# A change to a kernel

A Trainium2 kernel in raw Bass. Each change is traced through the code before it is run; then its result is given, and at the end why.

## The inputs

From the reference program:

~~~python
kernel_name = 'mk_metaformer_d1_conv_nchw512_c7bd1d'
~~~

The reference program's inputs, by name, type and shape:

~~~text
x: float32 [8, 512, 32, 32]
L0_conv_Wq: float32 [512, 512]
L0_conv_bq: float32 [512]
L0_conv_Wk: float32 [512, 512]
L0_conv_bk: float32 [512]
L0_conv_Wv: float32 [512, 512]
L0_conv_bv: float32 [512]
L0_conv_Wo: float32 [512, 512]
L0_conv_bo: float32 [512]
L0_ffn_Wa: float32 [3, 160, 160]
L0_ffn_ba: float32 [3, 160]
L0_ffn_Ws: float32 [3, 160, 160]
L0_ffn_bs: float32 [3, 160]
~~~

## The kernel

This version passes the check below. Parts that the changes do not touch are left out, as marked.

~~~python
from contextlib import ExitStack
import concourse.bass as bass
from concourse import mybir
ALU = mybir.AluOpType
ACT = mybir.ActivationFunctionType
AX = mybir.AxisListType
F32 = mybir.dt.float32
F32R = mybir.dt.float32r
P = 128
N_IMG, C, HW = 8, 512, 1024
HEADS = 8
D = C // HEADS
CT = C // P
ST = HW // P
NCH = HW // 512
STEPS = HEADS * ST
GE = 160
TAIL = GE - P
SEL = 112
NF = 32
ROUND = 12582912.0
QSCALE = 1.0 / 8.0
PER = {
    "f_x": 64, "f_wv": 32, "f_wqk0": 16, "f_wqk1": 16, "f_tok": 8, "f_copy": 8, "f_stat": 8, "f_aggr": 8, "f_var": 7, "f_std": 1,
    "f_norm": 8, "f_back": 8, "f_hi": 8, "f_lo": 8, "f_v": 8, "f_vhi": 8, "f_vlo": 8, "f_qk": 4, "f_qk_hi": 4, "f_qk_lo": 4,
    "f_kdup0": 16, "f_kdup1": 16,
    "a_w0": 48, "a_w1": 48, "a_scores": 64, "a_max": 64, "a_exp": 64, "a_recip": 64, "a_norm": 64, "a_tr": 128,
    "a_hi": 128, "a_lo": 128, "a_pv": 16, "a_obot": 16, "a_o": 16, "a_proj": 12, "a_proj_out": 12, "a_proj_hi": 12,
    "a_proj_lo": 12, "a_qk": 768,
    "b_wo": 32, "b_x0": 16, "b_x1": 16, "b_x2": 16, "b_x3": 16, "b_bias": 8, "b_ohi": 4, "b_olo": 4, "b_y": 8, "b_res": 8,
    "b_tok": 8, "b_copy": 8, "b_stat": 8, "b_aggr": 8, "b_var": 7, "b_std": 1, "b_sel": 1, "b_scale": 8, "b_feat": 1, "b_ft": 4,
    "b_ftc": 4, "b_l0": 12, "b_h1hi": 12, "b_h1lo": 12, "b_l1": 8, "b_h2top": 4, "b_h2sum": 4, "b_h2hi": 8, "b_h2lo": 8, "b_l2": 4, "b_yf": 4,
    "b_yt": 1, "b_add": 1, "b_back": 8, "b_out": 8, "b_store": 32,
}
def f32(ap):
    return ap.bitcast(F32)
def build(nc, x, wqk, bqk, wv, wo, bv, bo_rep, w0, w0mask, w1, w2, ident_d, ramp_d, iota_d, out):
    ctx = ExitStack()
    with ctx:
        def sb(name, shape, dt=F32, c=ctx):
            return c.enter_context(nc.sbuf_tensor(name, shape, dt))
        def ps(name, shape, c, dt=F32):
            return c.enter_context(nc.psum_tensor(name, shape, dt))
        def sem(name):
            return ctx.enter_context(nc.semaphore(name))
        wqk_s = nc.dram_tensor("wqk_split", (HEADS, P, 2, CT * P), F32, kind="Internal").ap()
        wv_s = nc.dram_tensor("wv_split", (P, 2, CT * C), F32, kind="Internal").ap()
        wo_s = nc.dram_tensor("wo_split", (P, 2, CT * C), F32, kind="Internal").ap()
        ident = sb("ident", [P, P])
        b_qk = sb("b_qk", [P, HEADS])
        b_v = sb("b_v", [P, HEADS])
        bo_all = sb("bo_all", [P, C])
        ramp = sb("ramp", [P, 16])
        iota = sb("iota", [P, 16])
        W0 = sb("W0", [NF, 3, P], F32R)
        W1H = sb("W1H", [P, 3, P], F32R)
        W1L = sb("W1L", [P, 3, P], F32R)
        W1T = sb("W1T", [P, 3, 2, D], F32R)
        W2S = sb("W2S", [P, 2, P], F32R)
        OT = sb("OT", [P, CT, HW])
        S = {n: sem(n) for n in [*PER, "b_vec"]}
        at_XH = nc.sbuf_base
        XH = sb("XH", [P, CT, HW], F32R)
        WO = nc.alloc_sbuf_tensor_at("WO", [P, 2, CT, C], F32R, offset=at_XH)
        at_XL = nc.sbuf_base
        XL = sb("XL", [P, CT, HW], F32R)
        X = nc.alloc_sbuf_tensor_at("X", [P, CT, HW], F32, offset=at_XL)
        at_VS = nc.sbuf_base
        VS = sb("VS", [P, ST, HEADS, 2 * D], F32R)
        QS = [sb(f"QS{i}", [P, HW], F32R) for i in range(2)]
        KHL = [sb(f"KHL{i}", [P, 2, HW], F32R) for i in range(2)]
        at_WQ = nc.sbuf_base
        WQ = [sb(f"WQ{i}", [P, 2, CT, P], F32R) for i in range(2)]
        WV = [z[:, :, :].rearrange("p a (b n) -> p (a b) n", n=C) for z in KHL]
        end_VS = at_VS + (ST - 2) * HEADS * 2 * D * 4
        XT = [nc.alloc_sbuf_tensor_at(f"XT{n}", [P, C], F32, offset=at_WQ + n * C * 4 if n < 4 else end_VS + (n - 4) * C * 4)
              for n in range(ST)]
        M = {
# ... lines 79 to 88 left out
        M["mask"] = sb("mask", [P, ST, 2])
# ... lines 90 to 101 left out
        base = nc.sbuf_base
        KB = 1024
        for n, name, shape, dt in ((0, "PH0", [P, ST, 512], F32R), (16 * KB, "PL0", [P, ST, 512], F32R),
                                   (32 * KB, "PH1", [P, ST, 512], F32R), (48 * KB, "PL1", [P, ST, 512], F32R),
                                   (0, "OH", [P, CT, HW], F32R), (16 * KB, "OL", [P, CT, HW], F32R),
                                   (0, "H1H0", [P, 3, 512], F32R), (6 * KB, "H1H1", [P, 3, 512], F32R),
                                   (12 * KB, "H1L0", [P, 3, 512], F32R), (18 * KB, "H1L1", [P, 3, 512], F32R),
                                   (24 * KB, "H2H", [P, 512], F32R), (26 * KB, "H2L", [P, 512], F32R),
                                   (28 * KB, "H2T", [P, 512], F32R),
                                   (68 * KB, "HTOP", [D, 512], F32), (70 * KB, "HSUM", [D, 512], F32),
                                   (32 * KB, "X1", [P, CT, HW], F32), (48 * KB, "FT", [NF, 2 * HW], F32R),
                                   (56 * KB, "YF", [8, 2 * HW], F32),
                                   (64 * KB, "PR0", [P, HW], F32), (68 * KB, "PR1", [P, HW], F32),
                                   (72 * KB, "OB0", [D, 512], F32), (74 * KB, "OB1", [D, 512], F32),
                                   (72 * KB, "F", [P, ST, 2, NF], F32), (74 * KB, "EQ", [P, ST, 2, 16], F32),
                                   (75 * KB, "Y8", [P, 2 * ST, 8], F32), (75 * KB + 512, "Y4", [P, 2, ST, 4], F32),
                                   (75 * KB + 768, "YS", [P, ST, 2, 2], F32), (75 * KB + 896, "YR", [P, ST, 2], F32),
                                   (75 * KB + 960, "CY", [P, ST], F32),
                                   (76 * KB, "HL", [P, 2, 512], F32R), (80 * KB, "QK", [P, 512], F32),
                                   (76 * KB, "XN", [P, ST, SEL], F32), (76 * KB + 3584, "G", [P, ST, 2, 5], F32),
                                   (80 * KB, "above", [P, ST, 64], F32), (82 * KB, "idx", [P, ST, 2, 2], F32),
                                   (82 * KB + 128, "tmp16", [P, 4 * ST], F32),
                                   (82 * KB + 256, "XNR", [P, ST, 2], F32R), (82 * KB + 320, "XNL", [P, ST, 2], F32),
                                   (0, "raw", [P, HEADS * CT * P], F32), (16 * KB, "hl", [P, 2, HEADS * CT * P], F32R),
                                   (48 * KB, "rawv", [P, CT, C], F32), (56 * KB, "rawo", [P, CT, C], F32),
                                   (48 * KB, "woh", [P, CT, C], F32R), (0, "wol", [P, CT, C], F32R),
                                   (64 * KB, "w0r", [NF, 3 * P], F32), (65 * KB + 512, "w0h", [NF, 3 * P], F32R),
                                   (67 * KB, "w0l", [NF, 3 * P], F32), (68 * KB + 512, "w1r", [P, 3 * 2 * P], F32),
                                   (71 * KB + 512, "w2r", [P, 2, P - 4], F32), (72 * KB + 512, "w0m", [NF, 2], F32)):
            M[name] = nc.alloc_sbuf_tensor_at(name, shape, dt, offset=base + n)
        for n in ("PH", "PL", "H1H", "H1L", "PR", "OB"):
            M[n] = [M[n + "0"], M[n + "1"]]
        w2r = M["w2r"]
        setup = {
            "ident": (M["ident"][:, :], ident_d), "wv": (M["rawv"][:, :, :].rearrange("p k n -> p (k n)"), wv),
            "wqk": (M["raw"][:, :], wqk), "wo": (M["rawo"][:, :, :].rearrange("p k n -> p (k n)"), wo),
            "small": [(b_qk[:, :], bqk), (b_v[D:P, :], bv), (bo_all[:, :], bo_rep), (ramp[:, :], ramp_d),
                      (iota[:, :], iota_d), (M["w0r"][:, :], w0), (M["w0m"][:, :], w0mask), (M["w1r"][:, :], w1),
                      (w2r[:, 0, :], w2[:, 0, :]), (w2r[0:D, 1, :], w2[0:D, 1, :]), (w2r[D:P, 1, :], w2[0:D, 1, :])],
        }
        B = {}
        for layout in ((("pS0", 2), ("pS1", 2), ("pT0", 1), ("pT1", 1), ("pJ", 1), ("pO", 1)),
                       (("pt0", 1), ("pt1", 1), ("pt2", 1), ("po0", 1), ("spare", 1), ("po1", 1), ("pa0", 1), ("pa1", 1)),
                       (("ph0", 1), ("ph1", 1), ("ph2", 1), ("pv0", 1), ("py", 1), ("pv1", 1))):
            with ExitStack() as banks:
                for n, k in layout:
                    B[n] = ps(n, [P, 512 * k], banks)
        order = schedule()
        with nc.Block() as block:
            @block.sync
            def _(sp):
                sync_program(sp, S, dram, setup, M)
            @block.tensor
            def _(pe):
                tensor_program(pe, order, S, M, B)
            @block.scalar
            def _(act):
                scalar_program(act, order, S, M, B)
            @block.vector
            def _(dve):
                vector_program(dve, order, S, M, B)
            @block.gpsimd
            def _(pool):
                gpsimd_program(pool, order, S, M, B)
def schedule():
# ... lines 167 to 173 left out
    last = """E64 H0 E65 E66 E67 H1 O0 O1 H2 O2 O3 E68 O4 H3 O5 O6 O7 U0 U1 U2 U3 S10 S15 U4 U5 U6 U7 S11 S12 S13 S20 S25
# ... lines 175 to 182 left out
def halves(ap, k):
    return ap.rearrange("p (a b) -> p a b", b=P)[:, :, k * D:(k + 1) * D]
def split_qk(dve, bank, QSb, KHb, KLb, bias, n):
    cs = slice(n * 512, (n + 1) * 512)
    dve.scalar_tensor_tensor(out=QSb[D:P, cs], in0=bank[0:D, :], scalar=bias[0:D, :], in1=f32(QSb[0:D, cs]),
                             op0=ALU.add, op1=ALU.subtract)
    return dve.scalar_tensor_tensor(out=KLb[D:P, cs], in0=bank[D:P, :], scalar=bias[D:P, :],
                                    in1=f32(KHb[D:P, cs]), op0=ALU.add, op1=ALU.subtract)
def part(n):
    return slice(0, ST) if n < 10 else slice((n // 10 - 1) * 4, n // 10 * 4)
def at(name, img, n):
    return img * PER[name] + n
def projection(g):
    if 3 <= g <= 8 and g != 6 or g == 9:
        k = g - 3 if g < 6 else g - 4
        return (2, k // 3, 4 * (k % 3), 4 * (k % 3) + 4)
    head, r = (g + 6) // ST + 1, (g + 6) % ST
    return (head, r // 4) + ((0, 2), (2, 5), (5, 10), (10, 12))[r % 4] if g >= 10 and head < HEADS else None
def copying(g):
    if g in (6, 10):
        return (2, g // 10)
    head, r = (g + 2) // ST + 1, (g + 2) % ST
    return (head, r // 4) if g >= 14 and r % 4 == 0 and head < HEADS else None
def sync_program(sp, S, dram, setup, M):
    KHL, WQ, WV, HL, QS = (M[k] for k in ("KHL", "WQ", "WV", "HL", "QS"))
    def wait(name, img, n):
        sp.wait_ge(S[name], at(name, img, n))
    def weights(h, name):
        sp.dma_start(f32(WQ[h % 2][:, :, :, :].rearrange("p a k n -> p a (k n)")), dram["wqk"][h]).then_inc(S[name], 16)
    def heads_0_and_1(j):
        for h in range(2):
            wait("f_qk_lo", j, NCH * (h + 1))
            sp.dma_start(f32(KHL[h][0:D, :, :]), f32(KHL[h][D:P, :, :])).then_inc(S[f"f_kdup{h}"], 16)
            weights(h + 2, f"a_w{h}")
    def store(i):
        for n in range(NCH):
            wait("b_out", i, 4 * (n + 1))
            cs = slice(n * 512, (n + 1) * 512)
            sp.dma_start(dram["out"][i, :, :, cs], M["X1"][:, :, cs]).then_inc(S["b_store"], 16)
# ... lines 222 to 226 left out
    for dst, src in setup["small"]:
        sp.dma_start(dst, src).then_inc(S["small_in"], 16)
    sp.dma_start(*setup["wo"]).then_inc(S["wo_in"], 16)
    sp.wait_ge(S["w_lo"], 1)
    for k in range(2):
# ... lines 232 to 245 left out
    for i in range(N_IMG):
# ... lines 247 to 272 left out
        for t in range(CT):
            sp.dma_start(M["X1"][:, t, :], dram["x"][i, :, t, :]).then_inc(S[f"b_x{t}"], 16)
        if i + 1 < N_IMG:
            wait("f_back", i + 1, 4)
# ... lines 277 to 281 left out
def gpsimd_program(pool, order, S, M, B):
    PR, HL, QK, X1, XT = (M[k] for k in ("PR", "HL", "QK", "X1", "XT"))
    def wait(name, img, n):
        pool.wait_ge(S[name], at(name, img, n))
    for kind, img, g in order:
        if kind == "A" and 0 <= g < STEPS:
            wait("a_recip", img, g + 1)
            pool.tensor_scalar(PR[g % 2][:, :], PR[g % 2][:, :], M["rinv"][:, g:g + 1], 1.0, ALU.mult, ALU.mult)\
                .then_inc(S["a_norm"], 1)
            if g >= 1 and copying(g - 1):
                h, n = copying(g - 1)
                wait("a_proj_hi", img, NCH * (h - 2) + n + 1)
                pool.tensor_tensor(HL[:, 1, :], QK[:, :], f32(HL[:, 0, :]), ALU.subtract).then_inc(S["a_proj_lo"], 1)
        elif kind == "H" and g == 0:
            if img == 0:
                pool.wait_ge(S["small_in"], 16 * 11)
            for t in range(CT):
                wait(f"b_x{t}", img, 16)
                for half in range(NCH):
                    xs = X1[:, t, half * 512:(half + 1) * 512]
                    pool.tensor_tensor(xs, xs, M["bo_all"][:, :], ALU.add).then_inc(S["b_bias"], 1)
        elif kind == "N":
            wait("f_var", img, 7)
            for s in range(ST):
                pool.tensor_scalar(XT[s][:, :], XT[s][:, :], M["f_r"][:, s:s + 1], M["f_nb"][:, s:s + 1], ALU.mult, ALU.add)\
                    .then_inc(S["f_norm"], 1)
        elif kind == "F" and (g == 0 or g == 2 and img == N_IMG - 1):
            wait("b_feat", img, 1 + g // 2)
            for s in range(ST) if img < N_IMG - 1 else range(2 * g, 2 * g + 4):
                tile = X1[:, :, s * P:(s + 1) * P]
                pool.tensor_scalar(tile, tile, M["r1"][:, s:s + 1], M["b_nb"][:, s:s + 1], ALU.mult, ALU.add)\
                    .then_inc(S["b_scale"], 1)
def tensor_program(pe, order, S, M, B):
    X, XT, XH, XL, OH, OL, WO, WV, VS, QS, KHL, WQ, PR, PH, PL, X1 = (M[k] for k in (
        "X", "XT", "XH", "XL", "OH", "OL", "WO", "WV", "VS", "QS", "KHL", "WQ", "PR", "PH", "PL", "X1"))
    ident, W0, W1H, W1L, W1T, W2S, H1H, H1L, H2H, H2L, H2T, FT, YF = (M[k] for k in (
        "ident", "W0", "W1H", "W1L", "W1T", "W2S", "H1H", "H1L", "H2H", "H2L", "H2T", "FT", "YF"))
    pS, pT, pt, po, pa, ph, pv = ([B[f"{n}{k}"] for k in range(c)] for n, c in (
        ("pS", 2), ("pT", 2), ("pt", 3), ("po", 2), ("pa", 2), ("ph", 3), ("pv", 2)))
    pJ, pO, py = (B[n] for n in ("pJ", "pO", "py"))
    pq = [pv[0], pv[1], pv[0], pa[1]]
    def wait(name, img, n):
        pe.wait_ge(S[name], at(name, img, n))
    def qk_passes(bank, W, chunk, first, last):
        passes = [(w, xx, k) for w, xx in ((0, XH), (1, XH), (0, XL)) for k in range(CT)]
        for n in range(first, last):
            w, xx, k = passes[n]
            mm = pe.matmul(bank[:, :], W[:, w, k, :], xx[:, k, chunk * 512:(chunk + 1) * 512],
                           start=(n == 0), stop=(n == len(passes) - 1))
        return mm
    def scores(i, g):
# ... lines 333 to 346 left out
        for n in range(NCH):
            cs = slice(n * 512, (n + 1) * 512)
            pe.matmul(pS[g % 2][:, cs], q, KHL[h % 2][:, 0, cs], start=True, stop=False)
            mm = pe.matmul(pS[g % 2][:, cs], q, KHL[h % 2][:, 1, cs], start=False, stop=True)
        mm.then_inc(S["a_scores"], 1)
    def turn(i, g):
        wait("a_norm", i, g + 1)
        for half in range(2):
            if g >= 1:
                wait("a_lo", i, 2 * (g - 1) + half + 1)
            elif half == 0 and i > 0:
                wait("b_yf", i - 1, 4)
            for k in range(4):
                kb = 4 * half + k
                mm = pe.transpose(pT[half][:, k * P:(k + 1) * P], PR[g % 2][:, kb * P:(kb + 1) * P], ident[:, :])
            mm.then_inc(S["a_tr"], 1)
    def values(i, ck, first, last):
        h = ck // 2
        if first == 0:
# ... lines 366 to 376 left out
        if last == ST:
            mm.then_inc(S["a_pv"], 1)
    def project(i, h, chunk, first, last):
        if first == 0:
            wait(f"a_w{h % 2}", i, 16 * (h // 2))
            if 2 * (h - 2) + chunk > 0:
                wait("a_proj_out", i, 2 * (h - 2) + chunk)
            elif i > 0:
                wait("b_out", i - 1, ST - 1)
        mm = qk_passes(pJ, WQ[h % 2], chunk, first, last)
        if last == 12:
            mm.then_inc(S["a_proj"], 1)
    def attend(i, g):
        if g >= 0 and g + 2 < STEPS:
# ... lines 391 to 401 left out
    def layer(i, l, q):
        if l == 0:
            wait("b_ftc", i, q + 1)
            if q == 0 and i == 0:
                pe.wait_ge(S["small"], 4)
            if q == 0 and i + 1 < N_IMG:
                wait("f_lo", i + 1, ST)
            for m in range(3):
                if q >= 1:
                    wait("b_h1lo", i, 3 * (q - 1) + m + 1)
                pe.matmul(ph[m][:, :], W0[:, m, :], FT[:, q * 512:(q + 1) * 512], start=True, stop=True)\
                  .then_inc(S["b_l0"], 1)
        elif l == 1:
            if q == 0:
                wait("b_ftc", i, 4 if i < N_IMG - 1 else 2)
            else:
                wait("b_h2sum", i, q)
            rows = [P, P, 2 * TAIL + 2]
            for k, K in enumerate(rows):
                wait("b_h1lo", i, 3 * q + k + 1)
                w = W1T[0:K, k, :, :].rearrange("p a b -> p (a b)")
                pe.matmul(pa[1][:, :], w, H1H[q % 2][0:K, k, :], start=(k == 0), stop=False)
                mm = pe.matmul(pa[1][:, :], w, H1L[q % 2][0:K, k, :], start=False, stop=(k == 2))
            mm.then_inc(S["b_l1"], 1)
            if q >= 1:
                wait("b_h2lo", i, 2 * q)
            for k, K in enumerate(rows):
                pe.matmul(pa[0][:, :], W1H[0:K, k, :], H1H[q % 2][0:K, k, :], start=(k == 0), stop=False)
                pe.matmul(pa[0][:, :], W1L[0:K, k, :], H1H[q % 2][0:K, k, :], start=False, stop=False)
                mm = pe.matmul(pa[0][:, :], W1H[0:K, k, :], H1L[q % 2][0:K, k, :], start=False, stop=(k == 2))
            mm.then_inc(S["b_l1"], 1)
        else:
            wait("b_h2lo", i, 2 * (q + 1))
            if q >= 1:
                wait("b_yf", i, q)
            pe.matmul(py[:, :], W2S[:, 1, :], H2T[:, :], start=True, stop=False)
            pe.matmul(py[:, :], W2S[:, 0, :], H2H[:, :], start=False, stop=False)
            pe.matmul(py[:, :], W2S[:, 0, :], H2L[:, :], start=False, stop=True).then_inc(S["b_l2"], 1)
    for kind, i, n in order:
        if kind == "A":
# ... lines 442 to 444 left out
        elif kind == "T":
            if n == 0:
                wait("f_x", i, 16 * CT)
                if i == 0:
                    pe.wait_ge(S["ident_in"], 16)
                if i > 0:
                    wait("a_exp", i - 1, STEPS)
            if n >= 3:
                wait("f_copy", i, n - 2)
            for t in range(CT):
                e = 2 * (n % CT) + n // CT
                mm = pe.transpose(pt[n % 3][:, t * P:(t + 1) * P],
                                  X[:, t, :].rearrange("p (m e) -> p e m", e=2 * CT)[:, e, :], ident[:, :])
            mm.then_inc(S["f_tok"], 1)
        elif kind == "B":
            wait("f_norm", i, n + 1)
            if n >= 3:
                wait("f_lo", i, n - 2)
            for t in range(CT):
                mm = pe.transpose(pt[n % 3][:, t * P:(t + 1) * P], XT[n][:, t * P:(t + 1) * P], ident[:, :])
            mm.then_inc(S["f_back"], 1)
        elif kind == "V":
            if n == 0 and i == 0:
                pe.wait_ge(S["w_lo"], 1)
            if n == 0 and i > 0:
                wait("f_wv", i - 1, 32)
# ... lines 471 to 477 left out
            for m, (z, w, k) in enumerate(passes):
                mm = pe.matmul(pv[n % 2][:, :], z[:, k, n * P:(n + 1) * P], WV[w][:, k, :],
                               start=(m == 0), stop=(m == len(passes) - 1))
            mm.then_inc(S["f_v"], 1)
        elif kind == "Q":
            h, chunk = divmod(n, NCH)
# ... lines 484 to 491 left out
        elif kind == "O":
            t, half = divmod(n, NCH)
            if n == 0:
                wait("b_wo", i, 32)
                wait("a_exp", i, STEPS)
            if n == 1:
                wait("a_lo", i, 2 * STEPS)
            if half == 0:
                wait("b_olo", i, t + 1)
# ... lines 501 to 503 left out
            for m, (z, w, k) in enumerate(passes):
                rows = z[:, k, t * 2 * P:(t + 1) * 2 * P].rearrange("p (c two) -> p c two", two=2)[:, :, half]
                mm = pe.matmul(po[n % 2][:, :], rows, WO[:, w, k, :], start=(m == 0), stop=(m == 11))
            mm.then_inc(S["b_y"], 1)
        elif kind == "U":
            if n < 2:
                wait("b_res", i, 7 if n < ST // 2 else 8)
                wait(*(("a_proj_out", i, 12), ("a_o", i, 16))[n])
            else:
                wait("b_copy", i, n - 1)
            if n == ST // 2:
                wait("b_res", i, 8)
            for t in range(CT):
                mm = pe.transpose(pa[n % 2][:, t * P:(t + 1) * P], X1[:, t, n * P:(n + 1) * P], ident[:, :])
            mm.then_inc(S["b_tok"], 1)
        elif kind == "F":
            if n == 0:
                wait("b_feat", i, 1)
                wait("b_copy", i, ST)
            if n == 2 and i == N_IMG - 1:
                wait("b_feat", i, 2)
                wait("b_res", i, 8)
            if n >= 2:
                wait("b_ftc", i, n - 1)
            bank = (pv if n >= 2 and i == N_IMG - 1 else pa)[n % 2]
            for k in range(4):
                nib, s = n % 2, n // 2 * 4 + k
                mm = pe.transpose(bank[0:NF, k * P:(k + 1) * P], M["F"][:, s, nib, :], ident[:, :])
            mm.then_inc(S["b_ft"], 1)
        elif kind == "L":
            layer(i, n // 10, n % 10)
        elif kind == "Y":
            if n < 10:
                wait("b_yf", i, 4)
                wait("b_h2lo", i, 8)
            else:
                wait("b_yf", i, n // 5)
                wait("b_ftc", i, 4)
            if n == 20:
                wait("b_out", i, 3)
            for j in range(2 * ST) if n < 10 else range(n // 10 * 8 - 8, n // 10 * 8):
                mm = pe.transpose((pa if n < 10 else pv)[0][:, 8 * j:8 * j + 8], YF[:, j * P:(j + 1) * P], ident[0:8, 0:8])
            mm.then_inc(S["b_yt"], 1)
        elif kind == "R":
            if n == 0:
# ... lines 549 to 551 left out
            if n == 1:
                if i + 1 < N_IMG:
                    wait("f_qk_lo", i + 1, 4)
                else:
                    wait("b_ftc", i, 4)
            if n >= 2:
                wait("b_out", i, n - 1)
            bank = (pa if i < N_IMG - 1 else pv)[n % 2]
            for t in range(CT):
                mm = pe.transpose(bank[:, t * P:(t + 1) * P], X1[:, t, n * P:(n + 1) * P], ident[:, :])
            mm.then_inc(S["b_back"], 1)
def scalar_program(act, order, S, M, B):
    XT, XH, OH, OT, VS, QS, KHL, PR, PH, OB, X1, HL, QK, WV = (M[k] for k in (
        "XT", "XH", "OH", "OT", "VS", "QS", "KHL", "PR", "PH", "OB", "X1", "HL", "QK", "WV"))
    b_qk, b_v, nmax, rsum = (M[k] for k in ("b_qk", "b_v", "nmax", "rsum"))
    pS, pT, pt, pa, ph, pv = ([B[f"{n}{k}"] for k in range(c)] for n, c in (
        ("pS", 2), ("pT", 2), ("pt", 3), ("pa", 2), ("ph", 3), ("pv", 2)))
    pJ, pO, py = (B[n] for n in ("pJ", "pO", "py"))
    pq = [pv[0], pv[1], pv[0], pa[1]]
    def wait(name, img, n):
        act.wait_ge(S[name], at(name, img, n))
    def exp(i, g):
        wait("a_max", i, g + 1)
        if g >= 2:
            wait("a_tr", i, 2 * (g - 1))
        elif g == 1 and i > 0:
            wait("b_h2lo", i - 1, 8)
        elif g == 0 and i == 0:
            act.wait_ge(S["small"], 4)
        act.activation(PR[g % 2][:, :], pS[g % 2][:, :], ACT.Exp, bias=nmax[:, g:g + 1],
                       accum_out=rsum[:, g:g + 1]).then_inc(S["a_exp"], 1)
    def attend(i, g):
# ... lines 584 to 602 left out
        if g < STEPS:
# ... lines 604 to 611 left out
            for half in range(2):
                wait("a_tr", i, 2 * g + half + 1)
                act.activation(PH[ck % 2][:, 4 * half:4 * half + 4, (g % 4) * P:(g % 4 + 1) * P],
                               pT[half][:, :].rearrange("p (k n) -> p k n", k=4), ACT.Copy).then_inc(S["a_hi"], 1)
        if copying(g):
            wait("a_proj_out", i, k + 1)
            if k > 0:
                wait("a_qk", i, 64 * k)
            act.activation(HL[:, 0, :], QK[:, :], ACT.Copy).then_inc(S["a_proj_hi"], 1)
    def setup(n):
        if n == 0:
            act.wait_ge(S["wv_in"], 16)
            act.activation(WV[0], M["rawv"][:, :, :], ACT.Copy).then_inc(S["w_hi"], 1)
        elif n < 3:
            if n == 1:
                act.wait_ge(S["wqk_in"], 16)
            act.activation(halves(M["hl"][:, 0, :], n - 1), halves(M["raw"][:, :], n - 1), ACT.Copy,
                           scale=QSCALE if n == 1 else 1.0).then_inc(S["w_hi"], 1)
        elif n == 3:
            act.wait_ge(S["wo_in"], 16)
            act.wait_ge(S["w_lo"], 1)
            act.activation(M["woh"][:, :, :], M["rawo"][:, :, :], ACT.Copy).then_inc(S["w_hi"], 1)
        elif n == 5:
            w1m = M["w1r"][:, :].rearrange("p (k m n) -> p k m n", k=3, m=2)
            act.wait_ge(S["small_in"], 16 * 11)
            act.activation(M["w0h"][:, :], M["w0r"][:, :], ACT.Copy).then_inc(S["w_hi"], 1)
            act.activation(M["W1H"][:, :, :], w1m[:, :, 0, :], ACT.Copy).then_inc(S["w_hi"], 1)
            act.activation(M["W1T"][:, :, 0, :], w1m[:, :, 1, 0:D], ACT.Copy).then_inc(S["w_hi"], 1)
            act.activation(M["W2S"][:, :, 0:4], M["w2r"][:, :, 0:4], ACT.Copy).then_inc(S["w_hi"], 1)
    for kind, i, n in order:
        if kind == "A":
            attend(i, n)
        elif kind == "W":
            setup(n)
        elif kind == "H":
# ... lines 647 to 649 left out
            wait("a_o", i, 4 * (n + 1))
            act.activation(OH[:, :, rows], OT[:, :, rows], ACT.Copy).then_inc(S["b_ohi"], 1)
        elif kind == "T":
            wait("f_tok", i, n + 1)
            act.activation(XT[n][:, :], pt[n % 3][:, :], ACT.Copy).then_inc(S["f_copy"], 1)
        elif kind == "N":
            wait("f_var", i, 1)
# ... lines 657 to 665 left out
        elif kind == "Q":
            h, chunk = divmod(n, NCH)
            cs = slice(chunk * 512, (chunk + 1) * 512)
            if n == 0 and i == 0:
                act.wait_ge(S["wv_out"], 32)
                act.wait_ge(S["small"], 1)
            wait("f_qk", i, n + 1)
            act.activation(QS[h][0:D, cs], pq[n][0:D, :], ACT.Identity, bias=b_qk[0:D, h:h + 1])
            act.activation(KHL[h][D:P, 0, cs], pq[n][D:P, :], ACT.Identity, bias=b_qk[D:P, h:h + 1])\
               .then_inc(S["f_qk_hi"], 1)
        elif kind == "U":
            wait("b_tok", i, n + 1)
            act.activation(X1[:, :, n * P:(n + 1) * P], pa[n % 2][:, :].rearrange("p (t n) -> p t n", t=CT), ACT.Copy)\
               .then_inc(S["b_copy"], 1)
        elif kind == "S" and n % 10 == 0:
            sl = part(n)
            wait("b_var", i, 8 if n == 20 else 1)
            act.activation(M["b_std"][:, sl], M["b_ev"][:, sl], ACT.Sqrt).then_inc(S["b_std"], 1)
        elif kind == "F":
            wait("b_ft", i, n + 1)
            bank = (pv if n >= 2 and i == N_IMG - 1 else pa)[n % 2]
            act.activation(M["FT"][:, n * 512:(n + 1) * 512], bank[0:NF, :], ACT.Copy).then_inc(S["b_ftc"], 1)
        elif kind == "L" and n < 10:
            for m in range(3):
                wait("b_l0", i, 3 * n + m + 1)
                if n >= 2 and m == 0:
                    wait("b_l1", i, 2 * (n - 1))
                act.activation(M["H1H"][n % 2][:, m, :], ph[m][:, :], ACT.Relu).then_inc(S["b_h1hi"], 1)
        elif kind == "L" and n < 20:
            q = n % 10
            wait("b_l1", i, 2 * q + 1)
            if q >= 1:
                wait("b_h2sum", i, q)
            act.activation(M["HTOP"][:, :], pa[1][D:P, :], ACT.Copy).then_inc(S["b_h2top"], 1)
            wait("b_h2sum", i, q + 1)
            if q >= 1:
                wait("b_l2", i, q)
            act.activation(M["H2T"][0:D, :], M["HSUM"][:, :], ACT.Relu).then_inc(S["b_h2hi"], 1)
            wait("b_l1", i, 2 * q + 2)
            act.activation(M["H2H"][:, :], pa[0][:, :], ACT.Relu).then_inc(S["b_h2hi"], 1)
        elif kind == "L":
            q = n % 10
            wait("b_l2", i, q + 1)
            act.activation(M["YF"][:, q * 512:(q + 1) * 512], py[0:8, :], ACT.Copy).then_inc(S["b_yf"], 1)
        elif kind == "R":
            wait("b_back", i, n + 1)
# ... lines 712 to 714 left out
def vector_program(dve, order, S, M, B):
    XT, XH, XL, OH, OL, OT, VS, QS, KHL, PR, PH, PL, OB, X1 = (M[k] for k in (
        "XT", "XH", "XL", "OH", "OL", "OT", "VS", "QS", "KHL", "PR", "PH", "PL", "OB", "X1"))
    pS, pT, pt, po, pa, ph, pv = ([B[f"{n}{k}"] for k in range(c)] for n, c in (
        ("pS", 2), ("pT", 2), ("pt", 3), ("po", 2), ("pa", 2), ("ph", 3), ("pv", 2)))
    pO = B["pO"]
    nmax, rsum, rinv, b_qk = (M[k] for k in ("nmax", "rsum", "rinv", "b_qk"))
    def wait(name, img, n):
        dve.wait_ge(S[name], at(name, img, n))
    def rowmax(i, g):
        wait("a_scores", i, g + 1)
        dve.tensor_reduce(nmax[:, g:g + 1], pS[g % 2][:, :], AX.X, ALU.max, negate=True).then_inc(S["a_max"], 1)
    def recip(i, g):
        wait("a_exp", i, g + 1)
        dve.reciprocal(rinv[:, g:g + 1], rsum[:, g:g + 1]).then_inc(S["a_recip"], 1)
# ... lines 730 to 757 left out
    def statistics(i, p, eps, n=0):
        sl = part(n)
        ev, stats, mv = M[p + "_ev"][:, sl], M[p + "_stats"], M[p + "_mv"]
        wait(p + "_stat", i, sl.stop)
        for s in range(sl.start, sl.stop):
            dve.bn_aggr(mv[:, s, :], stats[:, s, :]).then_inc(S[p + "_aggr"], 1)
        wait(p + "_aggr", i, sl.stop)
        dve.tensor_scalar(ev, mv[:, sl, 1], eps, None, ALU.add).then_inc(S[p + "_var"], 1)
    def scales(i, p, n=0):
        sl = part(n)
        ev, std, r, tmp, nb = (M[f"{p}_{k}"][:, sl] for k in ("ev", "std", "r", "tmp", "nb"))
        mv = M[p + "_mv"]
        if p == "b" and n != 25:
            wait("a_qk", i, PER["a_qk"])
            dve.memset(M["F"][:, :, :, :], 0.0)
            dve.memset(M["G"][:, :, :, :], 1.0)
        base = 7 if n == 25 else 0
        wait(p + "_std", i, 2 if n == 25 else 1)
        dve.reciprocal(r, std).then_inc(S[p + "_var"], 1)
        wait(p + "_var", i, base + 2)
        dve.tensor_tensor(tmp, r, r, ALU.mult).then_inc(S[p + "_var"], 1)
        wait(p + "_var", i, base + 3)
        dve.tensor_tensor(tmp, tmp, ev, ALU.mult).then_inc(S[p + "_var"], 1)
        wait(p + "_var", i, base + 4)
        dve.tensor_scalar(tmp, tmp, -0.5, 1.5, ALU.mult, ALU.add).then_inc(S[p + "_var"], 1)
        wait(p + "_var", i, base + 5)
        dve.tensor_tensor(r, r, tmp, ALU.mult).then_inc(S[p + "_var"], 1)
        wait(p + "_var", i, base + 6)
        dve.scalar_tensor_tensor(out=nb, in0=mv[:, sl, 0], scalar=-1.0, in1=r, op0=ALU.mult, op1=ALU.mult)\
           .then_inc(S[p + "_var"], 1)
        wait(p + "_var", i, base + 7)
    count = [0]
    def step(ins):
        ins.then_inc(S["b_vec"], 1)
        count[0] += 1
        dve.wait_ge(S["b_vec"], count[0])
    r, nb, XN, above, idx, cmp3, mask, mtmp, active, tmp16, XNR, XNL, G, F, Y8, Y4, YS, YR, EQ, CY = (M[k] for k in (
        "b_r", "b_nb", "XN", "above", "idx", "cmp3", "mask", "mtmp", "active", "tmp16", "XNR", "XNL", "G", "F",
        "Y8", "Y4", "YS", "YR", "EQ", "CY"))
    def select(i, n):
        sl = part(n)
        for s in range(sl.start, sl.stop):
            last = dve.tensor_scalar(XN[:, s, :], X1[:, 0, s * P:s * P + SEL], r[:, s:s + 1], nb[:, s:s + 1],
                                     ALU.mult, ALU.add)
        last.then_inc(S["b_sel"], 1)
        wait("b_sel", i, 2 if n > 20 else 1)
    def nibbles(i, n):
        sl = part(n)
        rows = sl.stop - sl.start
        group = above[:, sl, :].rearrange("p s (g k) -> p (s g) k", k=16)
        step(dve.tensor_scalar(above[:, sl, :], XN[:, sl, 16:80], 0.5, None, ALU.is_gt))
        step(dve.tensor_tensor(group, group, M["ramp"][:, :].unsqueeze(1).to_broadcast([P, rows * 4, 16]),
                               ALU.mult))
        flat = idx[:, sl, :, :].rearrange("p s a b -> p (s a b)")
        step(dve.tensor_reduce(flat, group, AX.X, ALU.max))
        tmp = tmp16[:, 4 * sl.start:4 * sl.stop]
        step(dve.tensor_scalar(tmp, flat, -1.0, 16.0, ALU.mult, ALU.add))
        step(dve.scalar_tensor_tensor(out=flat, in0=flat, scalar=0.5, in1=tmp, op0=ALU.is_gt, op1=ALU.mult))
    def features(i, n):
        sl = part(n)
        rows = sl.stop - sl.start
# ... lines 819 to 821 left out
        dve.tensor_copy(XNR[:, sl, :], XN[:, sl, 105:107])
        step(dve.tensor_scalar(mtmp[:, sl, 1], cmp3[:, sl, 1], -1.0, 1.0, ALU.mult, ALU.add))
        step(dve.tensor_tensor(mask[:, sl, 1], mtmp[:, sl, 0], mtmp[:, sl, 1], ALU.mult))
        dve.tensor_tensor(active[:, sl], mask[:, sl, 0], mask[:, sl, 1], ALU.add)
        dve.tensor_tensor(XNL[:, sl, :], XN[:, sl, 105:107], f32(XNR[:, sl, :]), ALU.subtract)
        for nib in range(2):
            dve.tensor_copy(G[:, sl, nib, 0:2], idx[:, sl, :, nib])
            last = dve.tensor_copy(G[:, sl, nib, 2:4], f32(XNR[:, sl, :]))
        step(last)
        for net in range(2):
            mk = mask[:, sl, net:net + 1]
            for nib in range(2):
                for base in (5 * net, 10 + 5 * net):
                    dve.tensor_tensor(F[:, sl, nib, base:base + 5], G[:, sl, nib, :],
                                      mk.to_broadcast([P, rows, 5]), ALU.mult)
                for base in (20 + 2 * net, 24 + 2 * net):
                    last = dve.tensor_tensor(F[:, sl, nib, base:base + 2], XNL[:, sl, :],
                                             mk.to_broadcast([P, rows, 2]), ALU.mult)
        last.then_inc(S["b_feat"], 1)
    def results(i, n):
        sl = part(n)
        rows = sl.stop - sl.start
        bank = pa[0] if n < 10 else pv[0]
        js = slice(2 * sl.start, 2 * sl.stop)
        wait("b_yt", i, 2 if n > 20 else 1)
        step(dve.tensor_copy(Y8[:, js, :].rearrange("p j k -> p (j k)"), bank[:, 8 * js.start:8 * js.stop]))
        for half in range(sl.start // 4, sl.stop // 4):
            y8 = Y8[:, 8 * half:8 * half + 8, :].rearrange("p (b s) k -> p b s k", b=2)
            last = dve.tensor_tensor(Y4[:, :, 4 * half:4 * half + 4, :], y8[:, :, :, 0:4], y8[:, :, :, 4:8], ALU.add)
        step(last)
        for nib in range(2):
            for v in range(2):
                y = Y4[:, nib, sl, 2 * v:2 * v + 2]
                last = dve.tensor_tensor(y, y, mask[:, sl, :], ALU.mult)
        step(last)
        for nib in range(2):
            y = Y4[:, nib, sl, :].rearrange("p s (v e) -> p s v e", e=2)
            last = dve.tensor_tensor(YS[:, sl, nib, :], y[:, :, :, 0], y[:, :, :, 1], ALU.add)
        step(last)
        yr = YR[:, sl, :]
        step(dve.tensor_scalar(yr, YS[:, sl, :, 0], -1.0, 16.0, ALU.max, ALU.min))
        step(dve.tensor_scalar(yr, yr, ROUND, None, ALU.add))
        step(dve.tensor_scalar(yr, yr, ROUND, None, ALU.subtract))
        step(dve.tensor_scalar(yr, yr, 0.0, 15.0, ALU.max, ALU.min))
        step(dve.scalar_tensor_tensor(out=yr, in0=yr, scalar=1.0, in1=active[:, sl].unsqueeze(2).to_broadcast([P, rows, 2]),
                                      op0=ALU.add, op1=ALU.mult))
        step(dve.tensor_scalar(yr, yr, -1.0, None, ALU.add))
        dve.tensor_scalar(CY[:, sl], YS[:, sl, 1, 1], 0.5, None, ALU.is_gt)
        for nib in range(2):
            last = dve.tensor_tensor(EQ[:, sl, nib, :], M["iota"][:, :].unsqueeze(1).to_broadcast([P, rows, 16]),
                                     YR[:, sl, nib:nib + 1].to_broadcast([P, rows, 16]), ALU.is_equal)
        step(last)
        wait("b_scale", i, sl.stop)
        wide = X1[:, 1, :].rearrange("p (s n) -> p s n", n=P)[:, sl, :]
        dve.scalar_tensor_tensor(out=wide[:, :, 0:32], in0=EQ[:, sl, :, :].rearrange("p s n k -> p s (n k)"),
                                 scalar=2.0, in1=wide[:, :, 0:32], op0=ALU.mult, op1=ALU.add)
        dve.tensor_tensor(wide[:, :, 32], wide[:, :, 32], CY[:, sl], ALU.add).then_inc(S["b_add"], 1)
    def setup(n):
# ... lines 880 to 882 left out
        elif n < 3:
            dve.wait_ge(S["w_hi"], n + 1)
            dve.scalar_tensor_tensor(out=halves(M["hl"][:, 1, :], n - 1), in0=halves(M["raw"][:, :], n - 1),
                                     scalar=QSCALE if n == 1 else 1.0, in1=f32(halves(M["hl"][:, 0, :], n - 1)),
                                     op0=ALU.mult, op1=ALU.subtract).then_inc(S["w_lo"], 1)
        elif n == 3:
            dve.wait_ge(S["w_hi"], 4)
            dve.tensor_tensor(M["wol"][:, :, :], M["rawo"][:, :, :], f32(M["woh"][:, :, :]), ALU.subtract).then_inc(S["w_lo"], 1)
        elif n == 4:
            dve.wait_ge(S["small_in"], 16 * 11)
            dve.tensor_scalar(b_qk[0:D, :], b_qk[0:D, :], QSCALE, None, ALU.mult).then_inc(S["small"], 1)
        elif n == 5:
            w0h, w0l, w0m, w1r, w2r, W0, W2S = (M[k] for k in ("w0h", "w0l", "w0m", "w1r", "w2r", "W0", "W2S"))
            w1m = w1r[:, :].rearrange("p (k m n) -> p k m n", k=3, m=2)
            dve.wait_ge(S["w_hi"], 8)
            dve.tensor_tensor(w0l[:, :], M["w0r"][:, :], f32(w0h[:, :]), ALU.subtract).then_inc(S["small"], 1)
            dve.tensor_tensor(M["W1L"][:, :, :], w1m[:, :, 0, :], f32(M["W1H"][:, :, :]), ALU.subtract)
            dve.tensor_tensor(M["W1T"][:, :, 1, :], w1m[:, :, 1, 0:D], f32(M["W1T"][:, :, 0, :]), ALU.subtract)
            dve.tensor_tensor(W2S[:, :, 4:8], w2r[:, :, 0:4], f32(W2S[:, :, 0:4]), ALU.subtract)
            dve.tensor_copy(W2S[:, :, 8:P], w2r[:, :, 4:P - 4])
            dve.wait_ge(S["small"], 2)
            dve.tensor_scalar(w0l[:, :], w0l[:, :], w0m[:, 1:2], None, ALU.mult).then_inc(S["small"], 1)
            dve.wait_ge(S["small"], 3)
            dve.scalar_tensor_tensor(out=W0[:, :, :].rearrange("p a b -> p (a b)"), in0=f32(w0h[:, :]), scalar=w0m[:, 0:1],
                                     in1=w0l[:, :], op0=ALU.mult, op1=ALU.add).then_inc(S["small"], 1)
    for kind, i, n in order:
        if kind == "A":
            attend(i, n)
        elif kind == "W":
            setup(n)
        elif kind == "H":
            rows = slice(n * 2 * P, (n + 1) * 2 * P)
            wait("b_ohi", i, n + 1)
            dve.tensor_tensor(OL[:, :, rows], OT[:, :, rows], f32(OH[:, :, rows]), ALU.subtract).then_inc(S["b_olo"], 1)
        elif kind == "O":
            t, half = divmod(n, NCH)
# ... lines 919 to 942 left out
        elif kind == "U":
            wait("b_copy", i, n + 1)
            dve.bn_stats(M["b_stats"][:, n, :], X1[:, :, n * P:(n + 1) * P]).then_inc(S["b_stat"], 1)
        elif kind == "S":
            if n % 10 == 0:
# ... lines 948 to 959 left out
        elif kind == "L" and n < 20:
            q = n % 10
            wait("b_h2top", i, q + 1)
            dve.tensor_tensor(M["HSUM"][:, :], pa[1][0:D, :], M["HTOP"][:, :], ALU.add).then_inc(S["b_h2sum"], 1)
            wait("b_h2hi", i, 2 * q + 1)
            dve.scalar_tensor_tensor(out=M["H2T"][D:P, :], in0=M["HSUM"][:, :], scalar=0.0, in1=f32(M["H2T"][0:D, :]),
# ... lines 966 to 969 left out
def kernel(x, L0_conv_Wq, L0_conv_bq, L0_conv_Wk, L0_conv_bk, L0_conv_Wv, L0_conv_bv, L0_conv_Wo, L0_conv_bo,
# ... lines 971 to 978 left out
    def by_channel(w):
        return w.T.reshape(CT, P, -1).transpose(1, 0, 2)
# ... lines 981 to 983 left out
    w0 = np.zeros((NF, 3, P), f)
    for net, (w, b) in enumerate(((wa, ba), (ws, bs))):
        cols = [w[0][:, i] for i in (0, 1, 35, 36)] + [b[0]]
        rows = [(5 * net + i, i) for i in range(5)] + [(10 + 5 * net + i, i) for i in range(5)]
# ... lines 988 to 994 left out
    w0mask = np.stack([takes_hi, 1 - takes_hi], axis=1)
    w1 = np.zeros((P, 3, 2, P), f)
    w2 = np.zeros((P, 2, P - 4), f)
    for net, (w, b) in enumerate(((wa, ba), (ws, bs))):
# ... lines 999 to 1008 left out
    arrays = {
# ... lines 1010 to 1021 left out
        "ramp": np.tile(np.arange(16, 0, -1, dtype=f)[None, :], (P, 1)),
        "iota": np.tile(np.arange(16, dtype=f)[None, :], (P, 1)),
# ... lines 1024 to 1026 left out
    aps = [nc.dram_tensor(k, v.shape, mybir.dt.from_np(v.dtype), kind="ExternalInput").ap()
           for k, v in arrays.items()]
    out = nc.dram_tensor("out_0", (N_IMG, C, HW), F32, kind="ExternalOutput").ap()
# ... lines 1030 to 1033 left out
~~~

## The check

Each version is built for the chip and then run in the instruction-level simulator with its race detector on. The run must end, and the outputs must be finite and agree with the reference within bounds. A version can fail by a data race, a semaphore race, a deadlock, NaN or inf, wrong values, a read of memory that it has not written, or a refusal by the build. The simulator fills memory that was never written with NaN and refuses most reads of bytes that still belong to an earlier tile.

## Change 1, to the kernel above

~~~diff
--- before.py
+++ after.py
@@ -52,7 +52,7 @@
         bo_all = sb("bo_all", [P, C])
         ramp = sb("ramp", [P, 16])
         iota = sb("iota", [P, 16])
-        W0 = sb("W0", [NF, 3, P], F32R)
+        W0 = sb("W0", [3 * NF, P], F32R)
         W1H = sb("W1H", [P, 3, P], F32R)
         W1L = sb("W1L", [P, 3, P], F32R)
         W1T = sb("W1T", [P, 3, 2, D], F32R)
@@ -109,7 +109,7 @@
                                    (24 * KB, "H2H", [P, 512], F32R), (26 * KB, "H2L", [P, 512], F32R),
                                    (28 * KB, "H2T", [P, 512], F32R),
                                    (68 * KB, "HTOP", [D, 512], F32), (70 * KB, "HSUM", [D, 512], F32),
-                                   (32 * KB, "X1", [P, CT, HW], F32), (48 * KB, "FT", [NF, 2 * HW], F32R),
+                                   (32 * KB, "X1", [P, CT, HW], F32), (48 * KB, "FT", [3 * NF, 2 * HW], F32R),
                                    (56 * KB, "YF", [8, 2 * HW], F32),
                                    (64 * KB, "PR0", [P, HW], F32), (68 * KB, "PR1", [P, HW], F32),
                                    (72 * KB, "OB0", [D, 512], F32), (74 * KB, "OB1", [D, 512], F32),
@@ -125,9 +125,9 @@
                                    (0, "raw", [P, HEADS * CT * P], F32), (16 * KB, "hl", [P, 2, HEADS * CT * P], F32R),
                                    (48 * KB, "rawv", [P, CT, C], F32), (56 * KB, "rawo", [P, CT, C], F32),
                                    (48 * KB, "woh", [P, CT, C], F32R), (0, "wol", [P, CT, C], F32R),
-                                   (64 * KB, "w0r", [NF, 3 * P], F32), (65 * KB + 512, "w0h", [NF, 3 * P], F32R),
-                                   (67 * KB, "w0l", [NF, 3 * P], F32), (68 * KB + 512, "w1r", [P, 3 * 2 * P], F32),
-                                   (71 * KB + 512, "w2r", [P, 2, P - 4], F32), (72 * KB + 512, "w0m", [NF, 2], F32)):
+                                   (64 * KB, "w0r", [3 * NF, P], F32), (65 * KB + 512, "w0h", [3 * NF, P], F32R),
+                                   (67 * KB, "w0l", [3 * NF, P], F32), (68 * KB + 512, "w1r", [P, 3 * 2 * P], F32),
+                                   (71 * KB + 512, "w2r", [P, 2, P - 4], F32), (72 * KB + 512, "w0m", [3 * NF, 2], F32)):
             M[name] = nc.alloc_sbuf_tensor_at(name, shape, dt, offset=base + n)
         for n in ("PH", "PL", "H1H", "H1L", "PR", "OB"):
             M[n] = [M[n + "0"], M[n + "1"]]
@@ -136,9 +136,12 @@
             "ident": (M["ident"][:, :], ident_d), "wv": (M["rawv"][:, :, :].rearrange("p k n -> p (k n)"), wv),
             "wqk": (M["raw"][:, :], wqk), "wo": (M["rawo"][:, :, :].rearrange("p k n -> p (k n)"), wo),
             "small": [(b_qk[:, :], bqk), (b_v[D:P, :], bv), (bo_all[:, :], bo_rep), (ramp[:, :], ramp_d),
-                      (iota[:, :], iota_d), (M["w0r"][:, :], w0), (M["w0m"][:, :], w0mask), (M["w1r"][:, :], w1),
+                      (iota[:, :], iota_d), (M["w1r"][:, :], w1),
                       (w2r[:, 0, :], w2[:, 0, :]), (w2r[0:D, 1, :], w2[0:D, 1, :]), (w2r[D:P, 1, :], w2[0:D, 1, :])],
         }
+        for m in range(3):
+            rows = slice(m * NF, (m + 1) * NF)
+            setup["small"] += [(M["w0r"][rows, :], w0[:, m * P:(m + 1) * P]), (M["w0m"][rows, :], w0mask)]
         B = {}
         for layout in ((("pS0", 2), ("pS1", 2), ("pT0", 1), ("pT1", 1), ("pJ", 1), ("pO", 1)),
                        (("pt0", 1), ("pt1", 1), ("pt2", 1), ("po0", 1), ("spare", 1), ("po1", 1), ("pa0", 1), ("pa1", 1)),
@@ -294,7 +297,7 @@
                 pool.tensor_tensor(HL[:, 1, :], QK[:, :], f32(HL[:, 0, :]), ALU.subtract).then_inc(S["a_proj_lo"], 1)
         elif kind == "H" and g == 0:
             if img == 0:
-                pool.wait_ge(S["small_in"], 16 * 11)
+                pool.wait_ge(S["small_in"], 16 * 15)
             for t in range(CT):
                 wait(f"b_x{t}", img, 16)
                 for half in range(NCH):
@@ -409,7 +412,8 @@
             for m in range(3):
                 if q >= 1:
                     wait("b_h1lo", i, 3 * (q - 1) + m + 1)
-                pe.matmul(ph[m][:, :], W0[:, m, :], FT[:, q * 512:(q + 1) * 512], start=True, stop=True)\
+                rows = slice(m * NF, (m + 1) * NF)
+                pe.matmul(ph[m][:, :], W0[rows, :], FT[rows, q * 512:(q + 1) * 512], start=True, stop=True)\
                   .then_inc(S["b_l0"], 1)
         elif l == 1:
             if q == 0:
@@ -528,7 +532,8 @@
             bank = (pv if n >= 2 and i == N_IMG - 1 else pa)[n % 2]
             for k in range(4):
                 nib, s = n % 2, n // 2 * 4 + k
-                mm = pe.transpose(bank[0:NF, k * P:(k + 1) * P], M["F"][:, s, nib, :], ident[:, :])
+                mm = pe.transpose(bank[0:3 * NF, k * P:(k + 1) * P],
+                                  M["F"][:, s, nib, :].unsqueeze(1).to_broadcast([P, 3, NF]), ident[:, :])
             mm.then_inc(S["b_ft"], 1)
         elif kind == "L":
             layer(i, n // 10, n % 10)
@@ -633,7 +638,7 @@
             act.activation(M["woh"][:, :, :], M["rawo"][:, :, :], ACT.Copy).then_inc(S["w_hi"], 1)
         elif n == 5:
             w1m = M["w1r"][:, :].rearrange("p (k m n) -> p k m n", k=3, m=2)
-            act.wait_ge(S["small_in"], 16 * 11)
+            act.wait_ge(S["small_in"], 16 * 15)
             act.activation(M["w0h"][:, :], M["w0r"][:, :], ACT.Copy).then_inc(S["w_hi"], 1)
             act.activation(M["W1H"][:, :, :], w1m[:, :, 0, :], ACT.Copy).then_inc(S["w_hi"], 1)
             act.activation(M["W1T"][:, :, 0, :], w1m[:, :, 1, 0:D], ACT.Copy).then_inc(S["w_hi"], 1)
@@ -684,7 +689,7 @@
         elif kind == "F":
             wait("b_ft", i, n + 1)
             bank = (pv if n >= 2 and i == N_IMG - 1 else pa)[n % 2]
-            act.activation(M["FT"][:, n * 512:(n + 1) * 512], bank[0:NF, :], ACT.Copy).then_inc(S["b_ftc"], 1)
+            act.activation(M["FT"][:, n * 512:(n + 1) * 512], bank[0:3 * NF, :], ACT.Copy).then_inc(S["b_ftc"], 1)
         elif kind == "L" and n < 10:
             for m in range(3):
                 wait("b_l0", i, 3 * n + m + 1)
@@ -889,7 +894,7 @@
             dve.wait_ge(S["w_hi"], 4)
             dve.tensor_tensor(M["wol"][:, :, :], M["rawo"][:, :, :], f32(M["woh"][:, :, :]), ALU.subtract).then_inc(S["w_lo"], 1)
         elif n == 4:
-            dve.wait_ge(S["small_in"], 16 * 11)
+            dve.wait_ge(S["small_in"], 16 * 15)
             dve.tensor_scalar(b_qk[0:D, :], b_qk[0:D, :], QSCALE, None, ALU.mult).then_inc(S["small"], 1)
         elif n == 5:
             w0h, w0l, w0m, w1r, w2r, W0, W2S = (M[k] for k in ("w0h", "w0l", "w0m", "w1r", "w2r", "W0", "W2S"))
@@ -903,7 +908,7 @@
             dve.wait_ge(S["small"], 2)
             dve.tensor_scalar(w0l[:, :], w0l[:, :], w0m[:, 1:2], None, ALU.mult).then_inc(S["small"], 1)
             dve.wait_ge(S["small"], 3)
-            dve.scalar_tensor_tensor(out=W0[:, :, :].rearrange("p a b -> p (a b)"), in0=f32(w0h[:, :]), scalar=w0m[:, 0:1],
+            dve.scalar_tensor_tensor(out=W0[:, :], in0=f32(w0h[:, :]), scalar=w0m[:, 0:1],
                                      in1=w0l[:, :], op0=ALU.mult, op1=ALU.add).then_inc(S["small"], 1)
     for kind, i, n in order:
         if kind == "A":
~~~

### Trace

1. The hunks, in order.
- `W0` goes from `[NF, 3, P]` to `[96, P]` F32R; `FT` from 32 to 96 partitions at 48 KB.
- `w0r`, `w0h`, `w0l` become `[96, P]`; `w0m` becomes `[96, 2]`.
- The `small` list loses two DMAs and gains six in a loop over `m`.
- The pool, ACT and DVE waits on `small_in` become `16 * 15`.
- The layer 0 matmul takes `W0[rows, :]` and `FT[rows, ...]`.
- The F transpose reads a threefold broadcast of `F` and writes 96 PSUM partitions; the ACT copy reads 96.
- The DVE write of `W0` is now 2-D.

2. DMA count. The old list is bqk, bv, bo, ramp, iota, w0, w0mask, w1 and three w2 entries: 11. The new literal has bqk, bv, bo, ramp, iota, w1 and three w2 entries: 9. The loop adds 2 for each of 3 values of `m`, making 15. `for dst, src in setup["small"]` increments by 16 each, for 240 in all, and the three changed waits ask for 240. Only the complete total meets them, so no partial completions of different DMAs can satisfy one. The loop runs while the dict is built, before `with nc.Block()`.

3. DMA shapes. `w0r` used to be `[32, 384]` and was filled from `w0` directly, so `w0[:, m * P:(m + 1) * P]` is `[32, 128]`: columns 0–127, 128–255, 256–383. The destinations are partitions 0–31, 32–63, 64–95, each `[32, 128]`. `w0mask` is `[32, 2]` and is copied to the same three row groups. All 96 rows of both tensors are written before ACT and DVE read them.

4. Weight preparation. ACT copies `w0r` to `w0h` and increments `w_hi`; DVE waits `w_hi` 8, subtracts into `w0l`, waits `small` 2, multiplies by `w0m[:, 1:2]`, waits 3, then writes `W0[:, :]`. Row m*32+r is given mask row r, so the values equal the old `W0[r, m, :]`. All inputs start at partition 0 and span 96 partitions, so one quadrant start is shared. `W0` is F32R written by an arithmetic op, as before. PE waits `small` 4 before its first layer 0 matmul.

5. Does any of the taller setup tensors overlap something live? Byte ranges per partition: `w0r` 64–64.5 KB, `w0h` 65.5–66 KB, `w0l` 67–67.5 KB. Each is a third of its old width and stays inside the `PR0` range. The new partitions 32–95 are also held by `w1r` at 68.5–71.5 KB and `w2r` at 71.5–72.5 KB (2*124*4 = 992 bytes), both disjoint. `w0m` takes 8 bytes at 72.5 KB, after `w2r` ends at 72.47 KB. The first exp waits `small` 4 before writing `PR0`, which follows the last DVE read of these. `OB0` and `F` reuse the `w0m` bytes much later, after attention has begun behind that same wait. Closed.

6. `FT` spans 48–56 KB (2048*4 = 8 KB). Partitions 32–95 there belong at other times to `PL1`, `rawv` and `woh`, which are all 128 partitions tall. `X1` ends at 48 KB and `YF` begins at 56 KB. Is there a tenant only on partitions 32–95? The allocation table lists none. The tenants before and after already overlapped rows 0–31, and each access is one instruction finishing as a whole, so their ordering carries over. The `PL` accesses are in the left-out `attend` and `values`; nothing printed suggests they are split by partition.

7. F transposes, n = 0: bank `pa[0]`, k = 0..3 write columns 0–127 up to 384–511 on partitions 0–95. Could an old reader still hold quadrants 1 and 2? `wait("b_copy", i, ST)` covers the full-height ACT reads for U. Q's n = 3 use of `pa[1]` reads halves 0–63 and 64–127. For image i+1 that precedes its U and F stages, and R already waits `f_qk_lo` 4 before the banks move on. For n = 2, `wait("b_ftc", i, 1)` covers the earlier read of `pa[0]`. In image 7, n = 2, 3 use `pv`, which shares bank 3 and bank 5 with `po`; `wait("b_res", i, 8)` covers those reads. Layer 1 overwrites `pa` only after `b_ftc` 4, or 2 in the last image. Closed.

8. Operand of the transpose. `M["F"][:, s, nib, :]` is `[128, 32]`; unsqueezed and broadcast it is `[128, 3, 32]` with steps 0 and 1, 96 columns. Partitions come from dim 0, and later dims are element steps, so a zero step is expressible. The output is 96 by 128 inside one bank, and row 32m+r carries feature r. Identity K is 128 on both sides. Would the builder insist on a 2-D input for transpose? The Trainium skill does not say; no printed line decides it. F is F32 and so is the bank, so the dtype match stands.

9. ACT copy: `bank[0:96, :]` to `FT[:, n*512:(n+1)*512]`, `[96, 512]` both sides, after `wait("b_ft", i, n + 1)`. Every partition read was written by the four transposes. Feature columns 28–31 of `F` come from the memset to 0.0, so there is no NaN.

10. Layer 0, q = 0: m = 0 uses rows 0–31, m = 1 rows 32–63, m = 2 rows 64–95. Stationary and moving starts agree, at 0, 32, 64, all legal row tile positions, K = 32, N = 512. The matmuls may overlap in the array. Do two row tiles meet in one bank? The outputs are `ph[0]`, `ph[1]`, `ph[2]`, banks 0, 1, 2. Between q and q+1, `wait("b_h1lo", i, 3 * (q - 1) + m + 1)` orders the reuse of `ph[m]`. Matmuls complete in order by the Trainium skill's tensor engine page, so `b_l0` counts 1, 2, 3 match m. q = 3 reads FT columns 1536–2047, after `b_ftc` 4.

11. FT reuse by the next image: its ACT copy follows `b_ft`, raised by PE transposes queued after this image's completed layer 0 work, whose results ACT has consumed through `b_l0`. All three row groups are covered, since the ACT waits include m = 2.

12. Left-out lines in `build`, `setup` and `kernel` could name `W0` or `small_in`; they are not guessed at. Printed facts show equal values, complete counts and no new overlap. The riskiest new access is the broadcast stationary operand of the F transpose: its data are closed by `wait("b_feat", i, 1)` and, for n = 2 and 3 of the last image, by `wait("b_feat", i, 2)`, and only a shape check in the builder stays open. The forecast is a pass.

Verdict before the run: it passes the check (chance of passing: 77 in 100).

### Result

The version was refused by the build.

~~~text
AssertionError: matmul: the stationary operand (lhsT) lowers to [[512, 128], [0, 3], [1, 32]], which must be a [K, M] pattern with exactly one free dimension (got 3 dims including the partition dim); slice or rearrange lhsT so its free dims merge (the compiler back end: "RHS AP can only have one free dimension")
  line 1035, in kernel: build(nc, *aps, out)
  line 157, in build: @block.tensor
  line 159, in _: tensor_program(pe, order, S, M, B)
  line 535, in tensor_program: mm = pe.transpose(bank[0:3 * NF, k * P:(k + 1) * P],
~~~

## Trying a fix

Step 8 left this open: it asked whether the builder would refuse the broadcast transpose input. The message answers it: `M["F"][:, s, nib, :].unsqueeze(1).to_broadcast([P, 3, NF])` is the stationary operand, and its `[0, 3]` and `[1, 32]` are two free dimensions where one is allowed. Steps 0 and 1 cannot merge, so the copies must be made elsewhere.

~~~diff
--- before.py
+++ after.py
@@ -533,6 +533,5 @@
             for k in range(4):
                 nib, s = n % 2, n // 2 * 4 + k
-                mm = pe.transpose(bank[0:3 * NF, k * P:(k + 1) * P],
-                                  M["F"][:, s, nib, :].unsqueeze(1).to_broadcast([P, 3, NF]), ident[:, :])
+                mm = pe.transpose(bank[0:NF, k * P:(k + 1) * P], M["F"][:, s, nib, :], ident[:, :])
             mm.then_inc(S["b_ft"], 1)
         elif kind == "L":
@@ -690,5 +689,7 @@
             wait("b_ft", i, n + 1)
             bank = (pv if n >= 2 and i == N_IMG - 1 else pa)[n % 2]
-            act.activation(M["FT"][:, n * 512:(n + 1) * 512], bank[0:3 * NF, :], ACT.Copy).then_inc(S["b_ftc"], 1)
+            for m in range(3):
+                last = act.activation(M["FT"][m * NF:(m + 1) * NF, n * 512:(n + 1) * 512], bank[0:NF, :], ACT.Copy)
+            last.then_inc(S["b_ftc"], 1)
         elif kind == "L" and n < 10:
             for m in range(3):
~~~

The transpose input is `[128, 32]` again, with one free dimension. ScalarE fills the three row groups of `FT` from the same 32 PSUM partitions, and only the last copy raises `b_ftc`, so every count stays. Queue `Q` already leaves its first activation without an increment, and `HTOP` already shifts partitions. The refusal came before layer 0 was fully built, so the matmuls starting at partitions 32 and 64 could still hide a second fault. Chance of passing: 82 in 100.

The patched version passed the check.

The run confirms that the plain `[128, 32]` slice is accepted and that three ScalarE copies into `FT` give right values with the counts of `b_ftc` unchanged; the patched version was not run on a chip. The patch cures the fault for the check. It keeps the row groups of layer 0 and gives up the threefold transpose and the single 96-partition copy. The printed code shows no other place to mend.

## Why change 1 failed

The deciding rule comes from the message: a stationary operand is a [K, M] pattern with exactly one free dimension. Two free dimensions merge only if the outer step equals the extent of the inner run, and a broadcast puts a zero there. Before change 1 the same slice went in without a broadcast, as one run of adjacent elements, which protected the transpose.

On a chip. The build refuses this version, so no program exists and nothing reaches a chip.

The trace in hindsight. Step 8 went wrong. It reached the right place, wrote the pattern down as "steps 0 and 1, 96 columns", and then left the question of the builder open with "no printed line decides it". The claim "so a zero step is expressible" took the general rule for an operand's later dimensions as enough for a stationary operand; that rule does not settle how many free dimensions this operand may have.

The printed stationary operands shown in full each had one free dimension, some of them with a step above 1, and `W1T` was flattened with `rearrange("p a b -> p (a b)")` before its matmul. That was a hint, though not the rule.

Step 12 named this operand as the riskiest access, closed its data by the `b_feat` waits and left the shape check open. That division was right, since a semaphore wait orders the data and says nothing about the operand's form, but the step still forecast a pass over the open check.

Steps 2, 5 and 10, on the DMA count, the setup byte ranges and the row tiles, hold, and the patched version passed with those parts unchanged.

To carry over. When a change feeds a broadcast or reshaped view to `pe.transpose` or to a matmul as stationary operand, write out its step and count pairs and check that all free dimensions merge into one. A step of 0 above a run of 32 does not merge.
